# A change to a kernel

A Trainium2 kernel in raw Bass. Each change is traced through the code before it is run; then its result is given, and at the end why.

## The inputs

From the reference program:

~~~python
kernel_name = 'mk_sandwich_d1_jaxref_r4_190b6e'
_drawn_inputs = setup_inputs
def setup_inputs(seed: int=0):
    np.random.seed(seed)
    _w = jnp.asarray
    def _L0_attn_setup():
        import jax, jax.numpy as jnp
        import numpy as np
        H = 16
        def rotate_half(x):
            x1 = x[..., ::2]
            x2 = x[..., 1::2]
            return jnp.concatenate((-x2, x1), axis=-1)
        def rope_cache(n, hd):
            freqs = 10000.0 ** (-jnp.arange(0, hd, 2, dtype=jnp.float32) / hd)
            angles = jnp.arange(n, dtype=jnp.float32)[:, None] * freqs
            sin = jnp.sin(angles)
            cos = jnp.cos(angles)
            sin = jnp.stack([sin, sin], axis=-1).reshape(n, hd)
            cos = jnp.stack([cos, cos], axis=-1).reshape(n, hd)
            return (sin, cos)
        key = jax.random.key(seed)
        k1, k2, k3 = jax.random.split(key, 3)
        dim, inner = (256, 256)
        x = jax.random.normal(k1, (2, 512, dim), dtype=jnp.float32)
        w_qkv = jax.random.normal(k2, (dim, 3 * inner), dtype=jnp.float32) * dim ** (-0.5)
        w_out = jax.random.normal(k3, (inner, dim), dtype=jnp.float32) * inner ** (-0.5)
        b_out = jnp.zeros((dim,), dtype=jnp.float32)
        return {'x': x, 'w_qkv': w_qkv, 'w_out': w_out, 'b_out': b_out}
    _L0_attn_in = _L0_attn_setup()
    def _L0_ffn_setup():
        import jax, jax.numpy as jnp
        import numpy as np
        TOP_K = 2
        key = jax.random.key(seed)
        ks = jax.random.split(key, 7)
        B, L, D, H, E, S = (2, 512, 256, 128, 16, 512)
        s = lambda fan_in: (1.0 / np.sqrt(fan_in)).astype(np.float32)
        return {'x': jax.random.normal(ks[0], (B, L, D), jnp.float32), 'gate_w': jax.random.normal(ks[1], (E, D), jnp.float32) * s(D), 'w1': jax.random.normal(ks[2], (E, H, D), jnp.float32) * s(D), 'w2': jax.random.normal(ks[3], (E, D, H), jnp.float32) * s(H), 'sfc1': jax.random.normal(ks[4], (S, D), jnp.float32) * s(D), 'sfc2': jax.random.normal(ks[5], (S, D), jnp.float32) * s(D), 'sfc3': jax.random.normal(ks[6], (D, S), jnp.float32) * s(S)}
    _L0_ffn_in = _L0_ffn_setup()
    _d = {'L0_attn_x': _L0_attn_in['x'], 'L0_attn_w_qkv': _L0_attn_in['w_qkv'], 'L0_attn_w_out': _L0_attn_in['w_out'], 'L0_attn_b_out': _L0_attn_in['b_out'], 'L0_ffn_gate_w': _L0_ffn_in['gate_w'], 'L0_ffn_w1': _L0_ffn_in['w1'], 'L0_ffn_w2': _L0_ffn_in['w2'], 'L0_ffn_sfc1': _L0_ffn_in['sfc1'], 'L0_ffn_sfc2': _L0_ffn_in['sfc2'], 'L0_ffn_sfc3': _L0_ffn_in['sfc3']}
    _x0 = _d['L0_attn_x']
    _d['L0_attn_x'] = jax.random.normal(jax.random.fold_in(jax.random.key(seed), 1), (8, 512, 256), dtype=_x0.dtype)
    del _x0
    return _d
def setup_inputs(seed=0):
    import zlib
    import numpy as np
    out = dict(_drawn_inputs(seed))
    spreads = {'L0_attn_b_out': (0.0, 0.1)}
    factors = {}
    for name, (base, spread) in spreads.items():
        noise = np.random.default_rng([zlib.crc32(name.encode()), seed]).standard_normal(out[name].shape)
        drawn = base * np.exp(spread * noise) if base else spread * noise
        out[name] = jnp.asarray(drawn.astype(out[name].dtype))
    for name, factor in factors.items():
        out[name] = (out[name] * factor).astype(out[name].dtype)
    return out
~~~

## The kernel

This version passes the check below. Parts that the changes do not touch are left out, as marked.

~~~python
import concourse.bass as bass
from concourse import mybir
from contextlib import ExitStack
B, N, D, H, HD = 8, 512, 256, 16, 16
P = 128
QT = N // P
DC = D // P
GH = 4
NG = H // GH
EPS = 1e-5
F32 = mybir.dt.float32
F32R = mybir.dt.float32r
ALU = mybir.AluOpType
ACT = mybir.ActivationFunctionType
AX = mybir.AxisListType
def later(count):
    return not isinstance(count, int) or count > 0
def attention(nc, ctx, x_in, w_qkv, cos_in, sin_in, ident_in, rows_in, X, O, ident, ident_r):
    def sb(name, shape, dt=F32):
        return ctx.enter_context(nc.sbuf_tensor(name, shape, dt))
    def ps(name, shape):
        return ctx.enter_context(nc.psum_tensor(name, shape, F32))
    def sem(name):
        return ctx.enter_context(nc.semaphore(name))
    w_raw = sb("w_raw", [P, DC, 3 * D])
    w_hi = sb("w_hi", [P, DC, 3 * D], F32R)
    w_lo = sb("w_lo", [P, DC, 3 * D], F32R)
    cos = sb("cos", [P, QT, HD])
    sin = sb("sin", [P, QT, HD])
    halves = sb("halves", [P, QT])
    zero = sb("zero", [P, D])
    stats = sb("stats", [P, QT, 6])
    meanvar = sb("meanvar", [P, QT, 2])
    vareps = sb("vareps", [P, QT])
    rstd = sb("rstd", [P, QT])
    xn = sb("xn", [P, QT, D])
    xt_hi = sb("xt_hi", [P, DC, N], F32R)
    xt_lo = sb("xt_lo", [P, DC, N], F32R)
# ... lines 39 to 52 stand in the diff
    ring = [ps(f"ring{i}", [P, 2, N]) for i in range(2)]
    av = ps("av", [P, N])
    misc = ps("misc", [P, N])
    held = sem("held")
    zero_done, filled, x_first, x_rest, w_loaded, tables = (
        sem(x) for x in "zero_done filled x_first x_rest w_loaded tables".split())
    w_hi_done, w_split, consts, ones_v, stats_done, aggr_done = (
        sem(x) for x in "w_hi_done w_split consts ones_v stats_done aggr_done".split())
    var_done, rstd_done, xn_done, xt_ps, xth_done, xtl_done = (
# ... lines 62 to 76 stand in the diff
        return (n // 8, n // 4 % 2, n % 4) if 0 <= n < NGT * 8 else None
    def av_at(G, r):
        if r % 2:
            return None
        Ga, kt = (G, r // 2 - 1) if r else (G - 1, QT - 1)
        return (Ga, kt) if 0 <= Ga < NGT else None
# ... lines 83 to 100 stand in the diff
    for G, r in ROUNDS + [(NGT, r) for r in range(4)]:
        if natural_at(G, r):
            RING.append(("nat", natural_at(G, r)))
        if normalised_at(G, r) is not None:
            RING.append(("n", normalised_at(G, r)))
    RING_AT = {use: i for i, use in enumerate(RING)}
    def number(Gn, p, t):
        return Gn * 8 + p * 4 + t
    def rope_products(engine, t, a, b, done):
        heads = lambda x: x.rearrange("p (h d) -> p h d", d=HD)
        src = heads(qk_raw[t % 2][:, :])
        c = cos[:, t, :].unsqueeze(1).broadcast_to([P, 2 * H, HD])
        engine.tensor_tensor(heads(a[:, :]), src, c, ALU.mult).then_inc(done, 1)
        for half in range(2):
# ... lines 115 to 122 stand in the diff
    def sync_engine(sp):
        sp.dma_start(X[:, 0:QT, :], x_v[:, 0:QT, :]).then_inc(x_first, 16)
        sp.dma_start(w_raw[:, :, :], w_v).then_inc(w_loaded, 16)
        sp.dma_start(ident[:, :], ident_in).then_inc(tables, 16)
        sp.dma_start(cos[:, :, :], cos_in.rearrange("(t p) d -> p t d", p=P)).then_inc(tables, 16)
        sp.dma_start(sin[:, :, :], sin_in.rearrange("(t p) d -> p t d", p=P)).then_inc(tables, 16)
        for b in range(1, B):
            sp.dma_start(X[:, b * QT:(b + 1) * QT, :], x_v[:, b * QT:(b + 1) * QT, :]).then_inc(x_rest, 16)
        sp.wait_ge(zero_done, 1)
# ... lines 132 to 152 stand in the diff
            pool.wait_ge(var_done, b + 1)
            if b > 0:
                pool.wait_ge(xn_done, b * QT)
            nc.gpsimd.tensor_tensor(rstd[:, :], vareps[:, :], halves[:, :], ALU.pow).then_inc(rstd_done, 1)
        def rope(b, t, elsewhere=2):
            n = b * QT + t
# ... lines 159 to 202 stand in the diff
                act.wait_ge(xt_ps, b * DC + n + 1)
                if b > 0 and n == 0:
                    act.wait_ge(v_ps, b * 2)
                nc.scalar.copy(xt_hi[:, n, :], bank[:, :]).then_inc(xth_done, 1)
            if what == "qk":
                act.wait_ge(qk_ps, b * QT + n + 1)
                if b * QT + n > 1:
                    act.wait_ge(qk_done, b * QT + n - 1)
                nc.scalar.copy(qk_raw[n % 2][:, :], bank[:, :]).then_inc(qk_out, 1)
            if what == "v":
                act.wait_ge(v_ps, b * 2 + n + 1)
                if b > 1 and n == 0:
                    act.wait_ge(av_ps, (b - 1) * NG * QT)
# ... lines 216 to 230 stand in the diff
            act.wait_ge(av_ps, G * QT + QT)
            if G > 0:
                act.wait_ge(nt_ps, G)
            nc.scalar.copy(o_t[:, :], av[:, :]).then_inc(ot_done, 1)
        act.wait_ge(tables, 48)
        nc.scalar.copy(ident_r[:, :], ident[:, :]).then_inc(w_hi_done, 1)
        act.wait_ge(w_loaded, 16)
        nc.scalar.copy(w_hi[:, :, :], w_raw[:, :, :]).then_inc(w_hi_done, 1)
        act.wait_ge(consts, 1)
        for job, (what, n) in enumerate(A_JOBS):
            a_job(0, what, n, (misc, av)[job % 2])
        for G, r in ROUNDS:
            if G >= 0:
                R = G * 8 + r
                act.wait_ge(sc_ps, R + 1)
                before = G * QT + r // 2 - 1
                if before > 0:
                    act.wait_ge(av_ps, before)
                nc.scalar.activation(probs[r // 2 % 2][r % 2][:, :, :], score[:, :, :], ACT.Exp,
                                     scale=HD ** -0.5).then_inc(exp_done, 1)
# ... lines 251 to 254 left out
        out_job(NGT - 1)
    def vector_engine(dve):
        def norm_stats(b, t):
            dve.sem_inc(held, 1)
            nc.vector.bn_stats(stats[:, t, :], X[:, b * QT + t, :]).then_inc(stats_done, 1)
        def norm_aggregate(b):
            dve.wait_ge(stats_done, b * QT + QT)
            dve.sem_inc(held, 1)
            for t in range(QT):
                nc.vector.bn_aggr(meanvar[:, t, :], stats[:, t, :]).then_inc(aggr_done, 1)
            dve.wait_ge(aggr_done, b * QT + QT)
            nc.vector.tensor_scalar_add(vareps[:, :], meanvar[:, :, 1], EPS).then_inc(var_done, 1)
        def norm_apply(b, t):
            if t == 0:
                dve.wait_ge(rstd_done, b + 1)
                if b > 0:
                    dve.wait_ge(xt_ps, b * DC)
            nc.vector.tensor_scalar(xn[:, t, :], X[:, b * QT + t, :], meanvar[:, t, 0:1], rstd[:, t:t + 1],
                                    ALU.subtract, ALU.mult).then_inc(xn_done, 1)
        def xt_low(b, c, bank=misc):
# ... lines 275 to 293 stand in the diff
            if Gn > 0:
                dve.wait_ge(on_done, Gn)
            view = ring[RING_AT["n", Gn] % 2][:, 0, :].rearrange("p (t i) -> p t i", i=2 * HD)
            nc.vector.reciprocal(rden[:, :], view[:, :, HD]).then_inc(rden_done, 1)
            dve.wait_ge(rden_done, Gn + 1)
            nc.vector.tensor_tensor(
                O[:, b * QT:(b + 1) * QT, g * GH * HD:(g + 1) * GH * HD].rearrange("p t (i j) -> p t i j", i=GH),
                view[:, :, 0:HD].rearrange("p (t i) j -> p t i j", t=QT),
                rden[:, :].rearrange("p (t i) -> p t i", t=QT).unsqueeze(3).broadcast_to([P, QT, GH, HD]),
                ALU.mult).then_inc(on_done, 1)
        dve.wait_ge(x_first, 16)
        for t in range(QT):
            norm_stats(0, t)
        norm_aggregate(0)
        dve.wait_ge(w_hi_done, 2)
        nc.vector.tensor_tensor(w_lo[:, :, :], w_raw[:, :, :], w_hi[:, :, :].bitcast(F32),
                                ALU.subtract).then_inc(w_split, 1)
        for t in range(QT):
            norm_apply(0, t)
        for c in range(DC):
            xt_low(0, c, (misc, av)[c])
        dve.wait_ge(tables, 48)
        for t in (1, 3):
            dve.wait_ge(qk_out, t + 1)
# ... lines 318 to 324 stand in the diff
        dve.wait_ge(x_rest, 16 * (B - 1))
        for t in range(QT):
            norm_stats(1, t)
        norm_aggregate(1)
        for t in range(QT):
            norm_apply(1, t)
        for G, r in ROUNDS + [(NGT, r) for r in range(4)]:
# ... lines 332 to 341 stand in the diff
                norm_stats(norm_at(G), r)
            if norm_at(G) is not None and r == 4:
                norm_aggregate(norm_at(G))
            if norm_at(G) is not None and r == 6:
                for t in range(QT):
                    norm_apply(norm_at(G), t)
    def tensor_engine(pe):
        def a_job(b, what, n, bank=misc):
            if what == "xt":
                if n == 0:
                    pe.wait_ge(xn_done, b * QT + QT)
                for t in range(QT):
                    last = nc.tensor.transpose(bank[:, t * P:(t + 1) * P], xn[:, t, n * P:(n + 1) * P], ident[:, :])
                last.then_inc(xt_ps, 1)
                return
            if what == "qk":
                if n == 0:
                    pe.wait_ge(xtl_done, b * DC + DC)
                tiles, cols, width = [n], slice(0, 2 * D), 2 * D
            else:
                tiles, cols, width = [2 * n, 2 * n + 1], slice(2 * D, 3 * D), D
            terms = [(k, t, c, x, w) for k, t in enumerate(tiles) for c in range(DC)
                     for x, w in ((xt_lo, w_hi), (xt_hi, w_lo), (xt_hi, w_hi))]
            for j, (k, t, c, x, w) in enumerate(terms):
                last = nc.tensor.matmul(bank[:, k * width:(k + 1) * width], x[:, c, t * P:(t + 1) * P], w[:, c, cols],
                                        start=j == 0, stop=j == len(terms) - 1, skip_group_check=True)
            last.then_inc(qk_ps if what == "qk" else v_ps, 1)
        def misc_free(job):
            if job not in MISC_BEFORE:
# ... lines 371 to 382 stand in the diff
                pe.wait_ge(qk_out, Gm * QT + n + 1)
            else:
                pe.wait_ge(v_done, Gm * 2 + n + 1)
# ... lines 386 to 405 stand in the diff
                what, which = RING[i - 2]
                if what == "nat":
                    pe.wait_ge(max_done, number(*which) + 1)
                else:
# ... lines 410 to 432 stand in the diff
            b, g = G // NG, G % NG
            pe.wait_ge(exp_done, G * 8 + kt * 2 + 2)
            if kt == 0:
                pe.wait_ge(v_done, b * 2 + 2)
                if G > 0:
                    pe.wait_ge(ot_done, G)
            for i in range(GH):
                last = nc.tensor.matmul(av[32 * i:32 * i + 32, :], v_aug[b % 2][:, kt, g * GH + i, :],
                                        probs[kt % 2][i // 2][:, i % 2, :], start=kt == 0, stop=kt == QT - 1)
            last.then_inc(av_ps, 1)
        def turn_back(Gn):
            pe.wait_ge(ot_done, Gn + 1)
            ring_free(("n", Gn))
            half = ring[RING_AT["n", Gn] % 2]
            for t in range(QT):
                last = nc.tensor.transpose(half[:, 0, t * P:(t + 1) * P], o_t[:, t * P:(t + 1) * P], ident[:, :])
            last.then_inc(nt_ps, 1)
        pe.wait_ge(w_hi_done, 2)
        pe.wait_ge(consts, 1)
        pe.wait_ge(xn_done, QT)
        read_out = {"xt": xtl_done, "qk": qk_out, "v": v_done}
        for job, (what, n) in enumerate(A_JOBS):
            if job == DC:
                pe.wait_ge(w_split, 1)
                pe.wait_ge(xtl_done, DC)
            elif job > DC:
                what_before, n_before = A_JOBS[job - 2]
                if what_before != "xt":
                    pe.wait_ge(read_out[what_before], n_before + 1)
            a_job(0, what, n, (misc, av)[job % 2])
        for G, r in ROUNDS + [TAIL]:
            if 0 <= G < NGT:
                scores(G, r % 2, r // 2)
            if natural_at(G, r):
                natural_scores(*natural_at(G, r))
            if normalised_at(G, r) is not None:
# ... lines 469 to 473 left out
        turn_back(NGT - 1)
    return sync_engine, gpsimd_engine, scalar_engine, vector_engine, tensor_engine
NT = B * QT
E, HID = 16, 128
S = 512
# ... lines 479 to 481 left out
class Chain:
    def __init__(self, engine, semaphore, per):
        self.engine, self.semaphore, self.per, self.round, self.n = engine, semaphore, per, 0, 0
    def start(self, round_):
        self.round, self.n = round_, 0
    def step(self, instruction):
        self.n += 1
        instruction.then_inc(self.semaphore, 1)
        self.engine.wait_ge(self.semaphore, self.round * self.per + self.n)
def for_rows(engine, row):
    row(0)
    with engine.Fori(1, B) as b:
# ... lines 494 to 508 left out
def feed_forward(nc, ctx, w_out, b_out, gate_t, experts_t, iota_in, upper_in, steps_in, rows128_in, rows_in, rows_out, out, X, O, ident):
    def sb(name, shape, dt=F32):
        return ctx.enter_context(nc.sbuf_tensor(name, shape, dt))
    def sem(name):
        return ctx.enter_context(nc.semaphore(name))
# ... lines 514 to 517 left out
    CHUNK = ALL // B
    weights = sb("weights", [P, ALL // P, 2, P], F32R)
    iota = sb("iota", [P, E])
    rows128 = sb("rows128", [P, NT])
    halves = sb("halves32", [P, QT])
    ids = sb("ids", [P, NT, 2])
    wts = sb("wts", [P, NT, 2])
    owner_i = sb("owner_i", [1, TILES], mybir.dt.int32)
    slots_i = sb("slots_i", [P, NT, 2], U32)
    def three(out_ap, pieces, first=True, last=True):
        k = 0
        for st, mv in pieces:
            for a, b in ((st[1], mv[0]), (st[0], mv[1]), (st[0], mv[0])):
# ... lines 531 to 533 left out
    def three_acc(out_ap, st, mv, start, stop):
        for k, (a, b) in enumerate(((st[1], mv[0]), (st[0], mv[1]), (st[0], mv[0]))):
# ... lines 536 to 545 left out
    def in_row(b):
        return not isinstance(b, int) or 0 <= b < B
    def row_steps(engine, step):
        for s in range(4):
            step(s)
        with engine.Fori(4, B - 1) as s:
# ... lines 552 to 554 left out
    with ExitStack() as sub:
# ... lines 556 to 558 left out
        small_in, small_hi, small_lo = (psem(x) for x in "small_in small_hi small_lo".split())
        raw_in, raw_hi, raw_lo = ([psem(f"{x}{h}") for h in range(2)] for x in ("raw_in", "raw_hi", "raw_lo"))
        flat_s, ta_s, ha_s, la_s, proj_s, bn1_s, ag1_s, var1_s, pow1_s, nmr1_s = (
            psem(x) for x in "flat ta ha la proj bn1 ag1 var1 pow1 nmr1".split())
        z_s, x1_s, bn2_s, ag2_s, var2_s, pow2_s, nmr2_s = (psem(x) for x in "z x1 bn2 ag2 var2 pow2 nmr2".split())
        x2_s, tc_s, keep_s, hc_s, lc_s, gate_s, lt_s, lg_s, chain_s, gap_s, ratio_s, route_s = (
            psem(x) for x in "x2 tc keep hc lc gate lt lg chain gap ratio route".split())
# ... lines 566 to 594 left out
        def sync(sp):
            sp.dma_start(small_raw[:, 0:GW], w_out).then_inc(small_in, 16)
            sp.dma_start(small_raw[:, GW:BIAS], gate_t).then_inc(small_in, 16)
            sp.dma_start(small_raw[:, BIAS:], b_out[None, :].broadcast_to([P, D])).then_inc(small_in, 16)
            sp.dma_start(iota[:, :], iota_in).then_inc(small_in, 16)
            sp.dma_start(rows128[:, :], rows128_in).then_inc(small_in, 16)
            def step(s):
                if in_row(s):
                    for h, (b0, n) in enumerate(PORTIONS):
                        if later(s):
                            sp.wait_ge(raw_lo[h], s)
                        sp.dma_start(raw[h][:, :], experts_t[:, bass.ds(s * CHUNK + b0 * P, n * P)]).then_inc(raw_in[h], 16)
            row_steps(sp, step)
        def gpsimd(pool):
            nc.gpsimd.memset(halves[:, :], -0.5).then_inc(halves_s, 1)
            pool.wait_ge(halves_s, 1)
            def step(s):
# ... lines 612 to 625 left out
                if in_row(s):
                    for h in range(2):
                        pool.wait_ge(raw_hi[h], s + 1)
                        nc.gpsimd.tensor_tensor(portion(s, h, 1), raw[h][:, :].rearrange("p (a r) -> p a r", r=P),
                                                portion(s, h, 0).bitcast(F32), ALU.subtract).then_inc(raw_lo[h], 1)
            row_steps(pool, step)
        def scalar(act):
            def split(s, h):
                act.wait_ge(raw_in[h], (s + 1) * 16)
                nc.scalar.copy(portion(s, h, 0), raw[h][:, :].rearrange("p (a r) -> p a r", r=P)).then_inc(raw_hi[h], 1)
            def copy_heads(b):
                if later(b):
                    act.wait_ge(ta_s, b * DC)
                nc.scalar.copy(heads[:, :, :], tiles_of(O, b)).then_inc(flat_s, 1)
            def step(s):
                if in_row(s):
                    for c in range(DC):
# ... lines 643 to 645 left out
                        nc.scalar.copy(ta_hi[:, c, :], bank_a[c][:, :]).then_inc(ha_s, 1)
# ... lines 647 to 656 left out
                if in_row(b):
# ... lines 658 to 660 left out
                    nc.scalar.copy(lt[:, :], bank_g[0:E, :]).then_inc(lt_s, 1)
# ... lines 662 to 668 left out
                if in_row(b):
                    for c in range(DC):
# ... lines 671 to 673 left out
                        nc.scalar.copy(tc_hi[:, c, :], bank_c[c][:, :]).then_inc(hc_s, 1)
# ... lines 675 to 683 left out
            nc.scalar.copy(small_h[:, :], small_raw[:, :]).then_inc(small_hi, 1)
            copy_heads(0)
            row_steps(act, step)
        def vector(dve):
# ... lines 688 to 703 left out
            def step(s):
                if in_row(s):
                    for c in range(DC):
                        dve.wait_ge(ha_s, s * DC + c + 1)
                        nc.vector.tensor_tensor(ta_lo[:, c, :], bank_a[c][:, :], ta_hi[:, c, :].bitcast(F32), ALU.subtract).then_inc(la_s, 1)
                e = s - 3
                if in_row(e):
# ... lines 711 to 717 left out
                    nc.vector.tensor_tensor(gap[:, :], top[:, :, 1], top[:, :, 0], ALU.subtract).then_inc(gap_s, 1)
# ... lines 719 to 723 left out
                if in_row(b):
                    dve.wait_ge(z_s, b * QT + QT)
                    nc.vector.tensor_tensor(tiles_of(X, b), tiles_of(X, b), tiles_of(O, b), ALU.add).then_inc(x1_s, 1)
                b = s - 2
                if in_row(b):
                    for c in range(DC):
                        dve.wait_ge(hc_s, b * DC + c + 1)
                        nc.vector.tensor_tensor(tc_lo[:, c, :], bank_c[c][:, :], tc_hi[:, c, :].bitcast(F32), ALU.subtract).then_inc(lc_s, 1)
# ... lines 732 to 756 left out
            nc.vector.tensor_tensor(small_l[:, :], small_raw[:, :], small_h[:, :].bitcast(F32), ALU.subtract).then_inc(small_lo, 1)
            row_steps(dve, step)
        def tensor(pe):
            def transposes(banks, src, sem):
                for c in range(DC):
                    for t in range(QT):
                        last = nc.tensor.transpose(banks[c][:, t * P:(t + 1) * P], src[:, t, c * P:(c + 1) * P], ident[:, :])
                    last.then_inc(sem, 1)
# ... lines 765 to 769 left out
            def step(s):
# ... lines 771 to 784 left out
                if in_row(s):
                    pe.wait_ge(la_s, s * DC + DC)
                    for k in range(2):
                        if later(s):
                            pe.wait_ge(z_s, s * QT - 2 + 2 * k)
                        for t in (2 * k, 2 * k + 1):
                            cols = slice(t * P, (t + 1) * P)
# ... lines 792 to 816 left out
    def shared_expert(stack, name, b0, moved_s, counted_s):
        (flat_s, tr_s, hi_s, lo_s, a_s, g_s, silu_s, h_s, hh_s, hl_s, y_s, out_s) = (
            stack.enter_context(nc.semaphore(f"{name}_{x}")) for x in "flat tr hi lo a g silu h hh hl y out".split())
# ... lines 820 to 826 left out
        class Steps:
            banks, out = bank_y, out_s
            def copy_row(act, r):
                if later(r):
                    act.wait_ge(tr_s, r * DC)
                nc.scalar.copy(flat[:, :, :], tiles_of(O, b0 + r)).then_inc(flat_s, 1)
            def high(act, r):
                for c in range(DC):
# ... lines 835 to 837 left out
                    nc.scalar.copy(t_hi[:, c, :], bank_t[c][:, :]).then_inc(hi_s, 1)
            def silus(act, r, n):
# ... lines 840 to 847 left out
                nc.scalar.copy(h_hi[n % 2][:, :], silu[n % 2][:, :]).then_inc(hh_s, 1)
            def keep(act, r):
# ... lines 850 to 852 left out
                for k in range(2):
                    nc.scalar.copy(O[:, bass.ds((b0 + r) * QT + 2 * k, 2), :].rearrange("p t d -> p (t d)"), bank_y[k][:, :]).then_inc(out_s, 1)
            def low(dve, r):
                for c in range(DC):
                    dve.wait_ge(hi_s, r * DC + c + 1)
                    nc.vector.tensor_tensor(t_lo[:, c, :], bank_t[c][:, :], t_hi[:, c, :].bitcast(F32), ALU.subtract).then_inc(lo_s, 1)
# ... lines 859 to 863 left out
            def hidden_low(dve, r, n):
                dve.wait_ge(hh_s, r * SC + n + 1)
                nc.vector.tensor_tensor(h_lo[n % 2][:, :], silu[n % 2][:, :], h_hi[n % 2][:, :].bitcast(F32), ALU.subtract).then_inc(hl_s, 1)
# ... lines 867 to 907 left out
    with ExitStack() as sub:
        psem = lambda name: sub.enter_context(nc.semaphore(name))
        sbt = lambda name, shape, dt=F32: sub.enter_context(nc.sbuf_tensor(name, shape, dt))
        in_s, hot_s, const_s, pe_s, chain_s, place_s, moved_s, row_s = (psem("s_" + x) for x in "in hot const pe chain place moved row".split())
        hot = [sbt(f"hot{k}", [P, NT, E]) for k in range(2)]
        both = sbt("both", [P, NT, E], F32R)
# ... lines 914 to 922 left out
        place = sbt("place", [P, NT, E])
# ... lines 924 to 930 left out
        def sync(sp):
            sp.dma_start(upper[:, :], upper_in).then_inc(in_s, 16)
            sp.dma_start(steps[:, :], steps_in[0:1, :]).then_inc(in_s, 16)
            sp.wait_ge(in_s, 32)
        def scalar(act):
# ... lines 936 to 944 left out
            nc.scalar.copy(upper_r[:, :], upper[:, :]).then_inc(const_s, 1)
# ... lines 946 to 957 left out
        def vector(dve):
# ... lines 959 to 963 left out
            nc.vector.tensor_tensor(both[:, :, :], hot[0][:, :, :], hot[1][:, :, :], ALU.add).then_inc(hot_s, 1)
            dve.wait_ge(pe_s, 1)
            chain.step(nc.vector.tensor_copy(run[0][:, :, :], bank_all))
            src = 0
            for shift in (1, 2, 4, 8, 16):
                nc.vector.tensor_copy(run[1 - src][:, 0:shift, :], run[src][:, 0:shift, :])
                chain.step(nc.vector.tensor_tensor(run[1 - src][:, shift:NT, :], run[src][:, shift:NT, :], run[src][:, 0:NT - shift, :], ALU.add))
                src = 1 - src
# ... lines 972 to 1013 left out
    with ExitStack() as sub:
        psem = lambda name: sub.enter_context(nc.semaphore(name))
        sbt = lambda name, shape, dt=F32: sub.enter_context(nc.sbuf_tensor(name, shape, dt))
        (xt_s, xhi_s, xlo_s, h_s, pre_s, silu_s, gt_s, ghi_s, glo_s, y_s, yb_s) = (
            psem("m_" + x) for x in "xt xhi xlo h pre silu gt ghi glo y yb".split())
        load_s = [psem(f"m_load{i}") for i in range(4)]
        store_s = [psem(f"m_store{i}") for i in range(2)]
        rows = [sbt(f"m_rows{i}", [P, 2, D]) for i in range(4)]
# ... lines 1022 to 1042 left out
        def sync(sp):
            def load(two, j, round_):
                if later(round_):
                    sp.wait_ge(xt_s, (two - 3) * 2)
                sp.dma_start(rows[j][:, :, :], in_v[bass.ds(two, 1)].rearrange("a p f d -> p (a f) d")).then_inc(load_s[j], 16)
# ... lines 1048 to 1052 left out
        def gpsimd(pool):
            def store(four, half):
                pool.wait_ge(yb_s, four * 4 + 4)
                pool.dma_start(out_v[bass.ds(four, 1)].rearrange("a p f d -> p (a f) d"), y[half][:, :, :]).then_inc(store_s[half], 16)
# ... lines 1057 to 1059 left out
            for half in range(2):
                pool.wait_ge(store_s[half], 16 * (TILES // 8))
        def scalar(act):
            def step(s, i, eight):
# ... lines 1064 to 1068 left out
                if valid(s):
# ... lines 1070 to 1072 left out
                    nc.scalar.copy(x_hi[i % 2][:, :], bank_x[i % 2][:, :]).then_inc(xhi_s, 1)
                if valid(s - 4):
                    j = (i - 4) % 8
                    before = eight if j < 4 else eight - 1
                    act.wait_ge(y_s, s - 3)
                    if j % 4 == 0 and later(before):
                        act.wait_ge(store_s[j // 4], before * 16)
                    nc.scalar.copy(y[j // 4][:, j % 4, :], bank_y[j % 2][:, :]).then_inc(yb_s, 1)
                if valid(s - 2):
# ... lines 1082 to 1084 left out
                    nc.scalar.copy(g_hi[i % 2][:, :], bank_g[i % 2][:, 0:P]).then_inc(ghi_s, 1)
            for_tiles(act, step, 4)
        def vector(dve):
            def step(s, i, eight):
                if valid(s):
                    dve.wait_ge(xhi_s, s + 1)
                    nc.vector.tensor_tensor(x_lo[i % 2][:, :], bank_x[i % 2][:, :], x_hi[i % 2][:, :].bitcast(F32), ALU.subtract).then_inc(xlo_s, 1)
                if valid(s - 1):
# ... lines 1093 to 1096 left out
                    nc.vector.tensor_reduce(pre[q][:, :], bank_h[q][:, :].rearrange("p (k r) -> p r k", k=2), AX.X, ALU.add).then_inc(pre_s, 1)
                if valid(s - 2):
                    dve.wait_ge(ghi_s, s - 1)
                    nc.vector.tensor_tensor(g_lo[i % 2][:, :], bank_g[i % 2][:, 0:P], g_hi[i % 2][:, :].bitcast(F32), ALU.subtract).then_inc(glo_s, 1)
            for_tiles(dve, step, 2)
        def tensor(pe):
            at_r = [pe.alloc_register(name=f"expert_at{j}") for j in range(8)]
            def step(s, i, eight):
# ... lines 1105 to 1126 left out
                if valid(s - 2):
# ... lines 1128 to 1130 left out
                    nc.tensor.transpose(bank_g[i % 2][:, 0:P], g[i % 2][:, :], ident[:, :]).then_inc(gt_s, 1)
# ... lines 1132 to 1142 left out
    with ExitStack() as sub:
        psem = lambda name: sub.enter_context(nc.semaphore("e_" + name))
        sbt = lambda name, shape, dt=F32: sub.enter_context(nc.sbuf_tensor("e_" + name, shape, dt))
        (sum0_s, sum_s, bn_s, ag_s, var_s, pow_s, nmr_s, z_s, res_s, out_s, held) = (
            psem(x) for x in "sum0 sum bn ag var pow nmr z res out held".split())
        rows_s = [psem(f"rows{i}") for i in range(2)]
# ... lines 1149 to 1156 left out
        def sync(sp):
            def row(b):
                sp.wait_ge(res_s, b + 1)
                sp.dma_start(out_v[:, bass.ds(b * QT, QT), :], tiles_of(X, b)).then_inc(out_s, 16)
            for_rows(sp, row)
            sp.wait_ge(out_s, 16 * B)
# ... lines 1163 to 1178 left out
        def scalar(act):
# ... lines 1180 to 1184 left out
            def pair(j, has_next):
# ... lines 1186 to 1208 left out
        def vector(dve):
            def add_expert(j, odd, k, t0):
# ... lines 1211 to 1213 left out
                for t in (t0, t0 + 1):
# ... lines 1215 to 1217 left out
                    nc.vector.scalar_tensor_tensor(one(O, n), picked[odd][t][k][:, :], wts[:, bass.ds(n, 1), k],
                                                   one(O, n), ALU.mult, ALU.add).then_inc((sum0_s, sum_s)[k], 1)
# ... lines 1220 to 1236 left out
            def residual(b):
                dve.wait_ge(z_s, b * QT + QT)
                nc.vector.tensor_tensor(tiles_of(X, b), tiles_of(X, b), tiles_of(O, b), ALU.add).then_inc(res_s, 1)
            def pair(j, has_next):
# ... lines 1241 to 1283 left out
def transformer_layer(nc, x, w_qkv, w_out, b_out, gate_t, experts_t, cos, sin, ident_in, iota,
                      upper, steps, rows128, rows_in, rows_out, out):
    with ExitStack() as ctx:
        X = ctx.enter_context(nc.sbuf_tensor("X", [P, NT, D], F32))
        O = ctx.enter_context(nc.sbuf_tensor("O", [P, NT, D], F32))
        ident = ctx.enter_context(nc.sbuf_tensor("identity", [P, P], F32))
        ident_r = ctx.enter_context(nc.sbuf_tensor("identity_r", [P, P], F32R))
# ... lines 1291 to 1297 left out
def kernel(L0_attn_x, L0_attn_w_qkv, L0_attn_w_out, L0_attn_b_out, L0_ffn_gate_w, L0_ffn_w1, L0_ffn_w2,
# ... lines 1299 to 1302 left out
    def rows(a):
# ... lines 1304 to 1339 left out
~~~

## The check

Each version is built for the chip and then run in the instruction-level simulator with its race detector on. The run must end, and the outputs must be finite and agree with the reference within bounds. A version can fail by a data race, a semaphore race, a deadlock, NaN or inf, wrong values, a read of memory that it has not written, or a refusal by the build. The simulator fills memory that was never written with NaN and refuses most reads of bytes that still belong to an earlier tile.

## Change 1, to the kernel above

~~~diff
--- before.py
+++ after.py
@@ -39,14 +39,17 @@
     qk_raw = [sb(f"qk_raw{i}", [P, 2 * D]) for i in range(2)]
     rope_a = sb("rope_a", [P, 2 * D])
     rope_b = sb("rope_b", [P, 2 * D])
-    qk = [sb(f"qk{i}", [P, 2 * NG, QT, GH * HD]) for i in range(2)]
+    qk = [sb(f"qk{i}", [P, QT, 2 * D]) for i in range(2)]
     v_aug = [sb(f"v_aug{i}", [P, QT, H, 2 * HD]) for i in range(2)]
-    stage_q = [sb(f"stage_q{i}", [P, QT, GH * 64], F32R) for i in range(3)]
-    stage_k = [sb(f"stage_k{i}", [P, QT, GH * 64], F32R) for i in range(2)]
-    q_st = [[sb(f"q_st{i}{p}", [P, N], F32R) for p in range(2)] for i in range(3)]
-    k_st = [[sb(f"k_st{i}{p}", [P, N], F32R) for p in range(2)] for i in range(3)]
+    turned_hi = [sb(f"turned_hi{k}", [P, N], F32R) for k in "qk"]
+    turned_lo = [sb(f"turned_lo{k}", [P, N], F32R) for k in "qk"]
+    q_st = [sb(f"q_st{i}", [P, 2, N], F32R) for i in range(4)]
+    k_st = [sb(f"k_st{i}", [P, 2, N], F32R) for i in range(4)]
     probs = [[sb(f"probs{k}{p}", [P, 2, N]) for p in range(2)] for k in range(2)]
-    negmax = [sb(f"negmax{p}", [P, QT, 2]) for p in range(2)]
+    negmax = [sb(f"negmax{i}", [P, 2, QT, 2]) for i in range(2)]
+    parts = sb("parts", [P, QT, 2, 2, 2])
+    part_r = sb("part_r", [P, QT, 2, 2], F32R)
+    max_rows = sb("max_rows", [2 * GH, N], F32R)
     o_t = sb("o_t", [P, N])
     rden = sb("rden", [P, QT * GH])
     score = ps("score", [P, 2, N])
@@ -62,15 +65,17 @@
         sem(x) for x in "var_done rstd_done xn_done xt_ps xth_done xtl_done".split())
     qk_ps, qk_out, v_ps, v_done, rope_part, rope_part_v, rope_sum, qk_done = (
         sem(x) for x in "qk_ps qk_out v_ps v_done rope_part rope_part_v rope_sum qk_done".split())
-    stage_hi, staged, tr_ps, q_done, k_done, nat_ps, max_done, nm_hi, nm_done = (
-        sem(x) for x in "stage_hi staged tr_ps q_done k_done nat_ps max_done nm_hi nm_done".split())
+    turn_ps, high_done, low_done, nat_ps, max_done, nm_hi, nm_done = (
+        sem(x) for x in "turn_ps high_done low_done nat_ps max_done nm_hi nm_done".split())
     mt_ps, mt_done, sc_ps, exp_done, av_ps, ot_done, nt_ps, rden_done, on_done = (
         sem(x) for x in "mt_ps mt_done sc_ps exp_done av_ps ot_done nt_ps rden_done on_done".split())
+    placed = [[sem(f"placed{i}{p}") for p in range(2)] for i in range(2)]
+    max_placed = [sem(f"max_placed{i}") for i in range(2)]
     x_v = x_in.rearrange("b (t p) d -> p (b t) d", p=P)
     w_v = w_qkv.rearrange("(c p) n -> p c n", p=P)
     NGT = B * NG
-    LEAD = 12
-    ROUNDS = [(G, r) for G in range(-2, NGT) for r in range(8)]
+    LEAD = 14
+    ROUNDS = [(G, r) for G in range(-3, NGT) for r in range(8)]
     TAIL = (NGT, 0)
     def natural_at(G, r):
         n = G * 8 + r + LEAD
@@ -83,18 +88,21 @@
     def normalised_at(G, r):
         return G - 1 if r == 3 and G > 0 else None
     A_JOBS = [("xt", 0), ("xt", 1), ("qk", 0), ("qk", 1), ("qk", 2), ("v", 0), ("qk", 3), ("v", 1)]
-    A_LEAD = 6
+    A_LEAD = 7
     A_TURN = [("xt", 0), ("xt", 1), ("qk", 0), ("qk", 1), ("qk", 2), ("qk", 3), ("v", 0), ("v", 1)]
+    def turn_at(G):
+        J = (G + 3) // 2
+        return J if G % 2 and J < NGT // 2 else None
     def misc_at(G, r):
-        if r in (0, 1, 4, 5):
-            job = ("q", "k")[r % 2], G + 2, r // 4
-        elif r in (2, 6):
-            job = "m", G + 1, r // 4
-        else:
-            what, n = A_TURN[(G + A_LEAD) % NG * 2 + r // 4]
+        if r == 3:
+            return ("m", G + 1, 0) if 0 <= G + 1 < NGT else None
+        if turn_at(G) is not None and r in (1, 2):
+            return "turn", turn_at(G), r - 1
+        if r in ((5, 7) if G % 2 else (1, 5)):
+            what, n = A_TURN[(G + A_LEAD) % NG * 2 + (r == (7 if G % 2 else 5))]
             job = what, (G + A_LEAD) // NG, n
             return job if 1 <= job[1] < B else None
-        return job if 0 <= job[1] < NGT else None
+        return None
     MISC = [(G, r, misc_at(G, r)) for G, r in ROUNDS if misc_at(G, r)]
     MISC_BEFORE = {now[2]: before[2] for before, now in zip(MISC, MISC[1:])}
     RING = []
@@ -115,8 +123,9 @@
             cols = slice(8 * half, 8 * half + 8)
             engine.tensor_tensor(heads(b[:, :])[:, :, cols], src[:, :, 1 - half::2],
                                  sin[:, t, cols].unsqueeze(1).broadcast_to([P, 2 * H, 8]), ALU.mult).then_inc(done, 1)
-    def by_group(x):
-        return x.rearrange("p (g c) -> p g c", c=GH * HD)
+    PLACED = 16 * 12
+    def wait_placed(engine, G, p):
+        engine.wait_ge(placed[G % 2][p], PLACED * (G // 2 + 1))
     def norm_at(G):
         b = (G + A_LEAD + 1) // NG
         return b if (G + A_LEAD + 1) % NG == 0 and 2 <= b < B else None
@@ -132,21 +141,47 @@
         fill = rows_in.rearrange("(n s p) d -> n p s d", n=4, p=P)
         for n in range(4):
             sp.dma_start(fill[n], zero[:, :].unsqueeze(1).broadcast_to([P, fill.shape[2], D])).then_inc(filled, 16)
+        def place(G, p):
+            J, half = G // 2, G % 2
+            for kind, (st, rows) in enumerate(((q_st[G % 4], ((0, 0), (16, 1), (32, 0))), (k_st[G % 4], ((0, 0), (16, 0), (32, 1))))):
+                if p == 0:
+                    sp.wait_ge(low_done, J * 2 + kind + 1)
+                if kind == 0 and p == 0 and G >= 4:
+                    sp.wait_ge(sc_ps, (G - 4) * 8 + 8)
+                for a in range(2):
+                    src = slice(HD * (half * GH + 2 * p + a), HD * (half * GH + 2 * p + a) + HD)
+                    for off, part in rows:
+                        sp.dma_start(st[64 * a + off:64 * a + off + HD, p, :].bitcast(F32),
+                                     (turned_hi, turned_lo)[part][kind][src, :].bitcast(F32)).then_inc(placed[G % 2][p], 16)
+        def place_maxima(G):
+            sp.wait_ge(mt_done, G + 1)
+            for p in range(2):
+                for a in range(2):
+                    i = 2 * p + a
+                    sp.dma_start(q_st[G % 4][64 * a + 48:64 * a + 50, p, :].bitcast(F32),
+                                 max_rows[2 * i:2 * i + 2, :].bitcast(F32)).then_inc(max_placed[G % 2], 16)
+        sp.wait_ge(consts, 1)
+        for G in range(-3, NGT):
+            if 0 <= G + 2 < NGT:
+                place(G + 2, 1)
+            if 0 <= G + 1 < NGT:
+                place_maxima(G + 1)
+            if G + 3 < NGT:
+                place(G + 3, 0)
         sp.wait_ge(filled, 64)
     def gpsimd_engine(pool):
         nc.gpsimd.memset(halves[:, :], -0.5)
         nc.gpsimd.memset(zero[:, :], 0.0).then_inc(zero_done, 1)
-        for i in range(3):
-            nc.gpsimd.memset(stage_q[i][:, :, :].bitcast(F32), 0.0)
-        for i in range(2):
-            nc.gpsimd.memset(stage_k[i][:, :, :].bitcast(F32), 0.0)
         for i in range(2):
             last = nc.gpsimd.memset(v_aug[i][:, :, :, :], 1.0)
         last.then_inc(ones_v, 1)
-        pool.wait_ge(ones_v, 1)
-        for i in range(2):
-            ones = stage_k[i][:, :, :].bitcast(F32).rearrange("p t (a r) -> p (t a) r", r=64)
-            last = nc.gpsimd.memset(ones[:, :, 48:50], 1.0)
+        for st in q_st + k_st:
+            last = nc.gpsimd.memset(st[:, :, :].bitcast(F32), 0.0)
+        last.then_inc(zero_done, 1)
+        pool.wait_ge(zero_done, 2)
+        for st in k_st:
+            for a in range(2):
+                last = nc.gpsimd.memset(st[64 * a + 32:64 * a + 64, :, :].bitcast(F32), 1.0)
         last.then_inc(consts, 1)
         pool.wait_ge(consts, 1)
         def row_scale(b):
@@ -159,44 +194,23 @@
             pool.wait_ge(qk_out, n + 1)
             if n > 0:
                 pool.wait_ge(qk_done, n)
+            if b > 1 and t == 0:
+                pool.wait_ge(turn_ps, (b - 1) * QT)
             rope_products(nc.gpsimd, t, rope_a, rope_b, rope_part)
             pool.wait_ge(rope_part, (n - elsewhere) * 3 + 3)
-            nc.gpsimd.tensor_tensor(qk[b % 2][:, :, t, :], by_group(rope_a[:, :]), by_group(rope_b[:, :]),
-                                    ALU.add).then_inc(qk_done, 1)
-        def stage(G):
-            b, g = G // NG, G % NG
-            if g == 0:
-                pool.wait_ge(qk_done, b * QT + QT)
-            if G >= 3:
-                pool.wait_ge(mt_ps, (G - 3) * 2 + 2)
-            if G >= 2:
-                pool.wait_ge(tr_ps, (G - 2) * 4 + 4)
-            q_src, k_src = (qk[b % 2][:, g + kind * NG, :, :].rearrange("p t (i j) -> p (t i) j", j=HD) for kind in range(2))
-            q_cols, k_cols = (buf[:, :, :].rearrange("p t (i c) -> p (t i) c", c=64) for buf in (stage_q[G % 3], stage_k[G % 2]))
-            for off in (0, 32):
-                last = nc.gpsimd.tensor_copy(q_cols[:, :, off:off + HD], q_src)
-            for off in (0, 16):
-                last = nc.gpsimd.tensor_copy(k_cols[:, :, off:off + HD], k_src)
-            last.then_inc(stage_hi, 1)
-            pool.wait_ge(stage_hi, G + 1)
-            nc.gpsimd.tensor_tensor(q_cols[:, :, 16:32], q_src, q_cols[:, :, 0:16].bitcast(F32), ALU.subtract).then_inc(staged, 1)
-            nc.gpsimd.tensor_tensor(k_cols[:, :, 32:48], k_src, k_cols[:, :, 0:16].bitcast(F32), ALU.subtract).then_inc(staged, 1)
+            nc.gpsimd.tensor_tensor(qk[b % 2][:, t, :], rope_a[:, :], rope_b[:, :], ALU.add).then_inc(qk_done, 1)
         pool.wait_ge(tables, 48)
         row_scale(0)
         for t in (0, 2):
             rope(0, t, t // 2)
         row_scale(1)
-        stage(0)
-        for G in range(-2, NGT):
+        for G in range(-3, NGT):
             b, turn = (G + A_LEAD) // NG, (G + A_LEAD) % NG
-            if turn in (2, 3) and 1 <= b < B:
-                rope(b, 2 * turn - 3)
-            if 0 < G + 3 < NGT:
-                stage(G + 3)
             if norm_at(G) is not None:
                 row_scale(norm_at(G))
             if turn in (1, 2) and 1 <= b < B:
-                rope(b, 2 * turn - 2)
+                for t in (2 * turn - 2, 2 * turn - 1):
+                    rope(b, t)
     def scalar_engine(act):
         def a_job(b, what, n, bank=misc):
             if what == "xt":
@@ -216,15 +230,18 @@
                 nc.scalar.copy(v_aug[b % 2][:, 2 * n:2 * n + 2, :, 0:HD].rearrange("p t h d -> p (t h) d"),
                                bank[:, :].rearrange("p (h d) -> p h d", d=HD)).then_inc(v_done, 1)
         def misc_job(what, Gm, p):
-            if what == "q":
-                act.wait_ge(tr_ps, Gm * 4 + 2 * p + 1)
-                nc.scalar.copy(q_st[Gm % 3][p][:, :], misc[:, :]).then_inc(q_done, 1)
-            elif what == "k":
-                act.wait_ge(tr_ps, Gm * 4 + 2 * p + 2)
-                nc.scalar.copy(k_st[Gm % 3][p][:, :], misc[:, :]).then_inc(k_done, 1)
+            if what == "turn":
+                act.wait_ge(turn_ps, Gm * 2 + p + 1)
+                if Gm > 0 and p == 0:
+                    for G in (2 * Gm - 2, 2 * Gm - 1):
+                        for pair in range(2):
+                            wait_placed(act, G, pair)
+                nc.scalar.copy(turned_hi[p][:, :], misc[:, :]).then_inc(high_done, 1)
             elif what == "m":
-                act.wait_ge(mt_ps, Gm * 2 + p + 1)
-                nc.scalar.copy(q_st[Gm % 3][p][:, :], misc[:, :]).then_inc(mt_done, 1)
+                act.wait_ge(mt_ps, Gm + 1)
+                if Gm > 0:
+                    act.wait_ge(max_placed[(Gm - 1) % 2], 64 * ((Gm - 1) // 2 + 1))
+                nc.scalar.copy(max_rows[:, :], misc[0:2 * GH, :]).then_inc(mt_done, 1)
             else:
                 a_job(Gm, what, p)
         def out_job(G):
@@ -275,19 +292,29 @@
             dve.wait_ge(xth_done, b * DC + c + 1)
             nc.vector.tensor_tensor(xt_lo[:, c, :], bank[:, :], xt_hi[:, c, :].bitcast(F32),
                                     ALU.subtract).then_inc(xtl_done, 1)
+        def turned_low(J, kind):
+            dve.wait_ge(high_done, J * 2 + kind + 1)
+            nc.vector.tensor_tensor(turned_lo[kind][:, :], misc[:, :], turned_hi[kind][:, :].bitcast(F32),
+                                    ALU.subtract).then_inc(low_done, 1)
         def row_max(Gn, p, t):
             dve.wait_ge(nat_ps, number(Gn, p, t) + 1)
-            if t == 0 and Gn > 0:
-                dve.wait_ge(nm_done, (Gn - 1) * 2 + p + 1)
-            nc.vector.tensor_reduce(negmax[p][:, t, :], ring[RING_AT["nat", (Gn, p, t)] % 2][:, :, :], AX.X, ALU.max,
+            if t == 0 and p == 0 and Gn > 1:
+                dve.wait_ge(nm_done, Gn - 1)
+            nc.vector.tensor_reduce(negmax[Gn % 2][:, p, t, :], ring[RING_AT["nat", (Gn, p, t)] % 2][:, :, :], AX.X, ALU.max,
                                     negate=True).then_inc(max_done, 1)
-        def max_split(Gn, p):
-            dve.wait_ge(max_done, number(Gn, p, QT - 1) + 1)
-            cols = stage_q[Gn % 3][:, :, p * P:p * P + P].rearrange("p t (a c) -> p t a c", c=64)
-            place = lambda off: cols[:, :, :, off:off + 1].rearrange("p t a r -> p t (a r)")
-            nc.vector.tensor_copy(place(48), negmax[p][:, :, :]).then_inc(nm_hi, 1)
-            dve.wait_ge(nm_hi, Gn * 2 + p + 1)
-            nc.vector.tensor_tensor(place(49), negmax[p][:, :, :], place(48).bitcast(F32), ALU.subtract).then_inc(nm_done, 1)
+        def max_split(Gn):
+            dve.wait_ge(max_done, number(Gn, 1, QT - 1) + 1)
+            if Gn > 0:
+                dve.wait_ge(mt_ps, Gn)
+            for p in range(2):
+                last = nc.vector.tensor_copy(part_r[:, :, p, :], negmax[Gn % 2][:, p, :, :])
+            last.then_inc(nm_hi, 1)
+            dve.wait_ge(nm_hi, Gn + 1)
+            for p in range(2):
+                nc.vector.tensor_copy(parts[:, :, p, :, 0], part_r[:, :, p, :].bitcast(F32))
+                last = nc.vector.tensor_tensor(parts[:, :, p, :, 1], negmax[Gn % 2][:, p, :, :], part_r[:, :, p, :].bitcast(F32),
+                                               ALU.subtract)
+            last.then_inc(nm_done, 1)
         def normalise(Gn):
             b, g = Gn // NG, Gn % NG
             dve.wait_ge(nt_ps, Gn + 1)
@@ -318,7 +345,7 @@
             pa, pb = (probs[1][0][:, i, :] for i in range(2))
             rope_products(nc.vector, t, pa, pb, rope_part_v)
             dve.wait_ge(rope_part_v, (t // 2 + 1) * 3)
-            nc.vector.tensor_tensor(qk[0][:, :, t, :], by_group(pa), by_group(pb), ALU.add).then_inc(rope_sum, 1)
+            nc.vector.tensor_tensor(qk[0][:, t, :], pa, pb, ALU.add).then_inc(rope_sum, 1)
             dve.wait_ge(rope_sum, t // 2 + 1)
             dve.wait_ge(qk_done, t)
             dve.sem_inc(qk_done, 1)
@@ -332,10 +359,12 @@
             before = misc_at(G, r - 1) if r else misc_at(G - 1, 7)
             if before and before[0] == "xt":
                 xt_low(*before[1:])
+            if before and before[0] == "turn":
+                turned_low(*before[1:])
             if natural_at(G, r):
                 row_max(*natural_at(G, r))
-            if r in (0, 4) and natural_at(G, r - 1):
-                max_split(*natural_at(G, r - 1)[0:2])
+            if r == 2 and 0 <= G + 1 < NGT:
+                max_split(G + 1)
             if normalised_at(G, r) is not None:
                 normalise(normalised_at(G, r))
             if norm_at(G) is not None and r < 4:
@@ -371,12 +400,10 @@
                 pe.wait_ge(qk_out, QT)
                 return
             what, Gm, n = MISC_BEFORE[job]
-            if what == "q":
-                pe.wait_ge(q_done, Gm * 2 + n + 1)
-            elif what == "k":
-                pe.wait_ge(k_done, Gm * 2 + n + 1)
+            if what == "turn":
+                pe.wait_ge(low_done, Gm * 2 + n + 1)
             elif what == "m":
-                pe.wait_ge(mt_done, Gm * 2 + n + 1)
+                pe.wait_ge(mt_done, Gm + 1)
             elif what == "xt":
                 pe.wait_ge(xtl_done, Gm * DC + n + 1)
             elif what == "qk":
@@ -386,20 +413,21 @@
         def misc_job(job):
             what, Gm, p = job
             misc_free(job)
-            if what in ("q", "k"):
-                pe.wait_ge(staged, Gm * 2 + 1 + (what == "k"))
-                src = stage_q[Gm % 3] if what == "q" else stage_k[Gm % 2]
-                done = tr_ps
+            if what == "turn":
+                b, half = Gm // 2, Gm % 2
+                pe.wait_ge(qk_done, b * QT + QT)
+                for t in range(QT):
+                    last = nc.tensor.transpose(misc[:, t * P:(t + 1) * P], qk[b % 2][:, t, (2 * p + half) * P:(2 * p + half + 1) * P],
+                                               ident[:, :])
+                last.then_inc(turn_ps, 1)
             elif what == "m":
-                pe.wait_ge(nm_done, Gm * 2 + p + 1)
-                src = stage_q[Gm % 3]
-                done = mt_ps
+                pe.wait_ge(nm_done, Gm + 1)
+                for t in range(QT):
+                    last = nc.tensor.transpose(misc[0:2 * GH, t * P:(t + 1) * P],
+                                               parts[:, t, :, :, :].rearrange("p a b c -> p (a b c)"), ident[:, :])
+                last.then_inc(mt_ps, 1)
             else:
                 a_job(Gm, what, p)
-                return
-            for t in range(QT):
-                last = nc.tensor.matmul(misc[:, t * P:(t + 1) * P], src[:, t, p * P:(p + 1) * P], ident_r[:, :], start=True, stop=True)
-            last.then_inc(done, 1)
         def ring_free(use):
             i = RING_AT[use]
             if i >= 2:
@@ -410,23 +438,23 @@
                     pe.wait_ge(on_done, which + 1)
         def natural_scores(Gn, p, t):
             if t == 0:
-                pe.wait_ge(k_done, Gn * 2 + p + 1)
+                wait_placed(pe, Gn, p)
             ring_free(("nat", (Gn, p, t)))
             half = ring[RING_AT["nat", (Gn, p, t)] % 2]
             for a in range(2):
                 rows = slice(64 * a, 64 * a + 48)
-                last = nc.tensor.matmul(half[:, a, :], q_st[Gn % 3][p][rows, t * P:(t + 1) * P], k_st[Gn % 3][p][rows, :],
+                last = nc.tensor.matmul(half[:, a, :], q_st[Gn % 4][rows, p, t * P:(t + 1) * P], k_st[Gn % 4][rows, p, :],
                                         start=True, stop=True)
             last.then_inc(nat_ps, 1)
         def scores(G, p, kt):
             R = G * 8 + kt * 2 + p
             if kt == 0:
-                pe.wait_ge(mt_done, G * 2 + p + 1)
+                pe.wait_ge(max_placed[G % 2], 64 * (G // 2 + 1))
             if R > 0:
                 pe.wait_ge(exp_done, R)
             for a in range(2):
                 rows = slice(64 * a, 64 * a + 64)
-                last = nc.tensor.matmul(score[:, a, :], k_st[G % 3][p][rows, kt * P:(kt + 1) * P], q_st[G % 3][p][rows, :],
+                last = nc.tensor.matmul(score[:, a, :], k_st[G % 4][rows, p, kt * P:(kt + 1) * P], q_st[G % 4][rows, p, :],
                                         start=True, stop=True)
             last.then_inc(sc_ps, 1)
         def attend(G, kt):
~~~

### Trace

1. The hunks, in order.
- Buffers: `qk` becomes [P, QT, 2D]. `stage_q` and `stage_k` go. `turned_hi/lo` and `max_rows` come. `q_st/k_st` become four slots [P, 2, N]. `negmax` gets two slots. `parts` and `part_r` are new.
- Semaphores: `turn_ps, high_done, low_done`, `placed[2][2]`, `max_placed[2]`. `LEAD` goes to 14, rounds start at -3, and `A_LEAD` is 7.
- `misc_at` gets "turn" and a single "m". `wait_placed` is new.
- Sync: `place` and `place_maxima` DMAs.
- Pool: memsets of `q_st/k_st`; `stage` is removed; both ropes of a turn run together.
- Scalar: turn and m copies. Vector: `turned_low`, a new `max_split`. Tensor: transposes, `wait_placed`, slots modulo 4.

2. Space. The old `stage_*`, `q_st`, `k_st` took 12288+8192+12288+12288 = 45056 bytes a partition. The new `turned_*` 8192, `q_st/k_st` 32768 and `max_rows` 2048 take 43008, plus a few hundred bytes. `qk` keeps 8192 a slot. No growth. PSUM tensors are unchanged.

3. Layout. `J` = 2b+half. The transpose reads columns `(2 * p + half) * P`: q at 0 or 128, k at 256 or 384. The 128 rows are eight heads, two groups. `place` takes `HD * (half * GH + 2 * p + a)` with half = G%2, which is the right head. The q rows hold hi, lo, hi; the k rows hi, hi, lo: the three wanted products. Rows 48 and 49 of k are 1.0; rows 50..63 of k are 1.0 against zeros in q. `parts[:, t]` flattens (p, a, hi/lo), so head i=2p+a lands in `max_rows[2i:2i+2]`, as `place_maxima` reads. Values agree.

4. Initial fill. Are rows written before read, and are memset and DMA ordered? Pool zeroes `q_st + k_st`, increments `zero_done` to 2, waits 2, writes ones at starts 32 and 96 (32 partitions each), then `consts`. Sync has `sp.wait_ge(consts, 1)` before any `place`. The older `sp.wait_ge(zero_done, 1)` is met by the `zero` memset, which comes first on the same queue. The removed `ones_v` wait guarded only the old ones memset.

5. DMA counts. `place` issues 2 kinds × 2 a × 3 rows = 12 DMAs, 192 = `PLACED`. The Trainium skill's DMA page warns that DMAs in flight sharing a semaphore can fill a partial count. Can place(G+2, p) increment before place(G, p) has ended? place(G+2, 0) follows `sp.wait_ge(low_done, J * 2 + kind + 1)` for J+1. That needs `high_done` of J+1, and ScalarE's turn with p=0 first runs `wait_placed` for 2J and 2J+1, both pairs. So generation one, 192, is complete before generation two is issued; place(G+2, 1) comes later still on the queue. This also protects `turned_hi/lo` from overwriting.

6. `max_placed`: 4×16 = 64 a group. place_maxima(G+2) waits `mt_done` G+3; the m copy of G+1, before it on ScalarE, waited `max_placed[G % 2]` at 64*(G//2+1). Ordered. The same wait guards `max_rows`.

7. Slot reuse. q_st[G%4] was last read by scores of G-4. `sp.wait_ge(sc_ps, (G - 4) * 8 + 8)` counts one per call, eight a group, so all are done; the natural matmuls of G-4 were earlier in TensorE's program order, where matmuls complete in order. The pair-1 and k DMAs follow that wait on the same queue. Maxima write rows 48:50, while natural matmuls read up to row 47. No overlap.

8. First rounds. turn_at(-3)=0, with jobs at r=1,2. The first MISC job has no predecessor and waits `qk_out` 4, which covers the last start-up use of misc. PE waits `qk_done` 4. ScalarE copies; DVE runs `turned_low` at (-3,2) and (-3,3). Sync at G=-3 places (0,0). natural_at(-2,2) is number 0 and waits `placed[0][0]` 192. At G=-2 come place(0,1) and place(1,0), both J=0. At (-1,1) ScalarE's turn 1 waits groups 0 and 1; place(1,1) is the first item of sync's G=-1, before place_maxima(0). No cycle.

9. Middle, G=1, J=2. ScalarE waits groups 2 and 3; place(3,1) opens sync's G=1 and follows place_maxima(1) (m at (0,3)) and place(3,0) (`sc_ps` ≥ 0, not needed for G<4). At G=5, J=4, place(7,0) asks `sc_ps` 32, scores of group 3, finished in round 3. `qk_done` 12 for batch 2 comes from ropes at pool G=2 and 3, fed by qk jobs at (2,1),(2,5),(3,5),(3,7). Rope(2,0) waits `turn_ps` 4: turns 0 and 1, both earlier.

10. `max_split(G+1)` at (G,2) needs number(G+1,1,3), whose row_max is at (G,1), earlier in DVE order. `mt_ps` ≥ Gn frees `parts` and implies the earlier split ended, so `part_r` is free too. `nm_hi` orders the hi copies before their reads. PE's m at (G,3) first waits `low_done` of turn p=1, made by DVE at (G,3), which stands before anything there that needs PE's m. Closed.

11. misc bank. Turn: ScalarE reads, then DVE behind `high_done`, then PE behind `low_done`. m: PE waits `mt_done`. xt at odd r=5,7 gets `xt_low` at r=6 and at next r=0. No two engines overlap.

12. Shifted A work. v of batch 2 is at (4,1), and ScalarE waits `av_ps` 16; attend(3,3) is at (4,0), before it. norm_at(0)=2, with xt of batch 2 at (1,5); row_scale(2) in pool's G=0 precedes no rope that DVE's round 0 needs. Does the new lead starve qk_raw? qk n waits `qk_done` b*4+n-1, supplied by ropes in the same order.

13. Last trips. Turn 15 is at G=27; place(31,0) at G=28, place(31,1) at 29, place_maxima(31) at 30; guards stop beyond. `max_split` in the tail is guarded by `G + 1 < NGT`.

14. Legality. The DMA page says an fp32r destination casts and is SWDGE only; both sides carry `.bitcast(F32)`, so the sync queue copy is plain. Values come from F32R-writing copies and, for `turned_lo`, an F32R-writing `ALU.subtract`. VectorE operands are one PSUM input each. The transpose of [128, 8] into `misc[0:2 * GH]` starts at partition 0. Whether the builder objects to an F32R matmul operand filled by a bitcast DMA, the Trainium skill does not say; lines 251-254 and 469-473 are left out.

15. Weighing: no fault was found. The riskiest access is the DMA overwriting of `q_st/k_st` slots and the shared `placed` counts, closed by `sp.wait_ge(sc_ps, (G - 4) * 8 + 8)` and ScalarE's `wait_placed` before `turned_hi`. The forecast is a pass.

Verdict before the run: it passes the check (chance of passing: 84 in 100).

### Result

The version passed the check. It also gave the right result on a Trainium2 chip.

## Why change 1 passed

A near version failed with a data race:

~~~text
RaceCondition: Serialization hazard (Pool instruction with Q7 core 0 writing SBUF partitions 32-47 then Pool instruction with Q7 core 2 writing SBUF partitions 32-47): the earlier instruction is Pool instruction #23 and engine Pool is only synchronized with Pool instructions through #16 when the current instruction issues; two Q7 cores both reading, or both writing, the same 16 SBUF partitions at the same time can corrupt data and hang the Pool engine (seen on trn2 hardware). Make the Pool engine wait for the earlier instruction's completion before it issues the current one.
Earlier instruction:
[cut]
~~~

From that version to this one:

~~~diff
--- before.py
+++ after.py
@@ -184,4 +184,5 @@
                 last = nc.gpsimd.memset(st[64 * a + 32:64 * a + 64, :, :].bitcast(F32), 1.0)
         last.then_inc(consts, 1)
+        pool.wait_ge(consts, 1)
         def row_scale(b):
             pool.wait_ge(var_done, b + 1)
~~~

The riskiest place is Pool's own queue. The new ones memsets write `st[64 * a + 32:64 * a + 64, :, :]`, so they start at partitions 32 and 96. Every other Pool operand printed in `attention` starts at 0. Q7 cores count from the operand's start, so core 0 writes partitions 32-47 in a start-32 memset, and core 2 writes them in a start-0 instruction.

Program order does not hold the cores together. The GPSIMD page says so for reads of another core's output; the message adds two cores writing the same 16 partitions.

Two waits close the two edges. `pool.wait_ge(zero_done, 2)` separates the start-0 zero memsets from the ones memsets. `pool.wait_ge(consts, 1)` separates the ones memsets from what follows, first the `ALU.pow` of `row_scale(0)`; the waits before it, `tables` and `var_done`, say nothing about Pool.

The near version lacks only the second wait. Its message fits: the earlier instruction, #23, has core 0 on 32-47, so likely the last start-32 memset. Pool was known complete only through #16, likely the last zero memset. The later instruction, core 2 on 32-47, is likely that `ALU.pow`. Sync's own `consts` wait orders only its DMAs.

The trace in hindsight. No step decided it fully: step 4 came nearest. It quotes the zero fill, `zero_done` at 2, "starts 32 and 96 (32 partitions each)" and `consts`, but credits `consts` only to Sync and never asks which Q7 core writes which partitions, so Pool's second wait goes unexamined. Step 15's riskiest access, the slot reuse, is truly closed, but the near version broke elsewhere.

One false wording: step 14, "VectorE operands are one PSUM input each"; the `max_split` operations read `negmax` and `part_r`, both SBUF, so none. The counts 192, 64, 32 and 43008 recount correctly.

The pass settles step 14's doubt for this kernel's bitcast DMAs, which fill F32R operands from other SBUF tensors. That step named lines 251-254 and 469-473 as left out.

To carry over. When a change adds a Pool compute instruction whose operand starts at a partition other than 0, map its Q7 cores from that start. Then check that a Pool wait on completion or an explicit drain stands both before and after it wherever a differently started Pool instruction reads the same 16 partitions that it reads, or writes the same 16 that it writes.
